# A change to a kernel

A Trainium2 kernel in raw Bass. Each change is traced through the code before it is run; then its result is given, and at the end why.

## The inputs

From the reference program:

~~~python
kernel_name = 'mk_gps_d1_gnn_r8_0f00c7'
~~~

The reference program's inputs, by name, type and shape:

~~~text
x: float32 [1250, 512]
src: int32 [20000]
dst: int32 [20000]
L0_gnn_W: float32 [512, 512]
L0_gnn_b: float32 [512]
L0_mix_Wq: float32 [512, 512]
L0_mix_bq: float32 [512]
L0_mix_Wk: float32 [512, 512]
L0_mix_bk: float32 [512]
L0_mix_Wv: float32 [512, 512]
L0_mix_bv: float32 [512]
L0_mix_Wo: float32 [512, 512]
L0_mix_bo: float32 [512]
L0_ffn_Wq: float32 [512, 512]
L0_ffn_Wgate: float32 [512, 4]
L0_ffn_Wk: float32 [512, 512]
L0_ffn_Wv: float32 [512, 512]
L0_ffn_Wb: float32 [512, 8]
L0_ffn_Wa: float32 [512, 8]
L0_ffn_A_log: float32 [8]
L0_ffn_dt_bias: float32 [8]
L0_ffn_Wg: float32 [512, 512]
L0_ffn_o_norm_weight: float32 [64]
L0_ffn_Wo: float32 [512, 512]
~~~

## The kernel

This version passes the check below. Parts that the changes do not touch are left out, as marked.

~~~python
# ... lines 1 to 3 stand in the diff
import numpy as np
N, D, H, DH = 1250, 512, 8, 64
P = 125
NT = N // P
KC = D // 128
NE = 20000
EPP = NE // P
E = 4
SLOTS = 2 * N
CL = 64
SCH = 2 * CL
NSC = -(-SLOTS // SCH)
PSLOTS = NSC * SCH
NCK = 2 * NSC
HB = H // 2
HW2 = HB * DH
QKV = 3 * HW2
WB = 4
SC = 9
NB = 2 * NT
SW = NB * SC
PLACES = SC * 128
UC = 16
LB = NT // 2
GROUPS = ((0, 5), (5, 10), (0, 4), (4, 8), (8, 10))
XR = 112
GAMMA_AT = 7
EARLY = 5
LATE = 7
LAST_ROWS = ((8, 0), (8, 1), (9, 0), (9, 1), (8, 2), (9, 2))
FEATURE_ORDER = [(t, w) for t in range(2, NT - 2) for w in range(3)] + list(LAST_ROWS)
DECAY_AT = (9, 0)
ROOTS_BEHIND = {(2, 2): 0, (3, 0): 1, (3, 2): 2, **{(t, 0): t - 1 for t in range(4, NT)}, (8, 2): 9}
DUMP = 3 * 2 * NT
MAXR = -(-NE // PLACES)
ROUND_STEPS = 10
RB = EPP // UC
FILLS = 8
OW = 126
HN = N // 2
LEVELS = 5
FLIP = 3
SEGS = [(0, 4), (4, 4), (8, 2)]
SB = 4
SR = 3
NEXT_ROWS = {2: (5, 6), 3: (7, 8), 4: (9,)}
SORT_FROM = 5
SORT_KV = 16
UNITS = KC * len(SEGS)
G_FLOOR = -110.0
BIAS_STEPS = 10
def consts():
    i = np.arange(P)
    lt = (i[:, None] < i[None, :]).astype(np.float32)
    r = np.arange(128) % CL
    row, col = r[:, None], np.arange(CL)[None, :]
    eye = (row == col).astype(np.float32)
    parts = [eye]
    for lv in range(LEVELS):
        s = 1 << lv
        off = (row // (2 * s) == col // (2 * s)) & (row // s % 2 == 1) & (col // s % 2 == 0)
        if lv >= FLIP:
# ... lines 66 to 79 left out
def gps_layer(nc, d, out):
# ... lines 81 to 85 left out
    with ctx:
# ... lines 87 to 98 left out
        with nc.sbuf_tensor("cnt_r", [128, NT * N], f32r) as cnt_r:
# ... lines 100 to 135 left out
        tB = sb("tB", [128, 2, D])
# ... lines 137 to 195 left out
        c_pos = sb("c_pos", [P, 2, NT])
        c_w = sb("c_w", [P, 2, NT])
        c_m = sb("c_m", [P, 2, NT])
        c_f = sb("c_f", [P, 2, NT])
        c_t = sb("c_t", [P, 2, NT])
        sp_t = sb("sp_t", [P, 4, NT])
        posi = sb("posi", [128, 2, NT], i32)
        gb = sb("gb", [128, NT, 2, 2 * H])
        nrm = sb("nrm", [128, 4, 2 * H])
        bet = sb("bet", [128, NCK, HB])
        bdec = sb("bdec", [128, NCK, HB])
        gtot = sb("gtot", [128, NCK, HB])
        stepT = sb("stepT", [128, 3, CL])
        headT = sb("headT", [128, 3, CL])
        gamT = sb("gamT", [128, 3, CL])
        pairs16 = sb("pairs16", [128, CL], f16)
        zpad = zeros16[0:PSLOTS - SLOTS, :].bitcast(f32)
        state = sb("state", [128, 2, HB, DH])
        sdec = big[:, 18 * D:18 * D + HW2].rearrange("p (j e) -> p j e", e=DH)
        xTu = xT[:, :, :].rearrange("p k n -> p (k n)")
        Wu = W[:, 0:4, :, :].rearrange("p w k n -> p (w k n)")
        def unit(buf, n):
            return buf[:, n * D:(n + 1) * D].rearrange("p (a n) -> p a n", n=CL)
        def half_unit(buf, n):
            return buf[:, n * D // 2:(n + 1) * D // 2].bitcast(f16).rearrange("p (a n) -> p a n", n=CL)
        tAu, tBu, tCu = (t[:, :, :].rearrange("p a n -> p (a n)") for t in (tA, tB, tC))
        ot = [big[:, s * D:(s + 1) * D].rearrange("p (c n) -> p c n", c=2) for s in range(2)]
        xnu = xn[:, :, :].rearrange("p a n -> p (a n)")
        arow = [unit(rows_all, s) for s in range(2)]
        grow = [unit(rows_all, 2 + s) for s in range(2)]
        EBS = [unit(rows_all, 4 + s) for s in range(2)]
        EB = [unit(xnu, s) for s in range(2)]
        qkn = [big[:, (10 + 2 * s) * D:(12 + 2 * s) * D] for s in range(2)]
        kp = [unit(big, 14 + s) for s in range(2)]
        vp = [unit(big, 16 + s) for s in range(2)]
        kqF = [buf[:, n * D:(n + 2) * D].rearrange("p (a w n) -> p a w n", w=2, n=CL) for buf, n in ((big, 22), (xTu, 0))]
        kF, qF = ([f[:, :, w, :] for f in kqF] for w in range(2))
        kG = [[unit(xTu, 2 + 2 * p + s) for s in range(2)] for p in range(2)]
        AT = [unit(big, 21), xTu[:, 3 * (N + 3) + 1:3 * (N + 3) + 1 + D].rearrange("p (a n) -> p a n", n=CL)]
        kD = [[unit(Wu, 2 * p + s) for s in range(2)] for p in range(2)]
        qG = [[unit(Wu, 4 + 2 * p + s) for s in range(2)] for p in range(2)]
        PT = [[unit(Wu, 8 + 2 * p + s) for s in range(2)] for p in range(2)]
        TF = [[unit(big, 8 + 11 * p + s) for s in range(2)] for p in range(2)]
        lateT = [gbp[:, :, :].rearrange("p c n -> p (c n)"), iota[:, :].bitcast(f32)] + [xT[:, k, LATE * P:N] for k in (2, 3)]
        T0, TT, RES = (unit(big, 2 + n) for n in range(3))
        RES16, FIX16 = (half_unit(big, 4 + n) for n in range(2))
        AT16 = [half_unit(tAu, s) for s in range(2)]
        B16 = [[half_unit(tAu, 2 + s) for s in range(2)], [half_unit(big, 14 + s) for s in range(2)]]
        TM = [tBu[:, s * D:(s + 1) * D].bitcast(f16).rearrange("p (a w n) -> p a w n", w=2, n=CL) for s in range(2)]
        TT16, MT16 = ([m[:, :, w, :] for m in TM] for w in range(2))
        yv = [tCu[:, c * HW2:(c + 1) * HW2].rearrange("p (j e) -> p j e", e=DH) for c in range(2)]
        zt = [tCu[:, D + c * HW2:D + (c + 1) * HW2].rearrange("p (j e) -> p j e", e=DH) for c in range(2)]
        MB, TB, TTB, DA, DB = (0, 1), (2, 4), (3, 5), 6, 7
        bank = ctx.enter_context(nc.psum_tensor("bank", [128, 8, 512], f32))
        S = {n: sem(n) for n in (
            "consts_loaded", "ident_loaded", "edges_loaded", "bias_loaded", "small_loaded",
            "eps_added", "rstd_done", "xn_done", "xT_psum", "xT_done", "iota_loaded",
            "k_psum", "relu_step", "k_exp", "k_done", "v_psum", "v_done", "kv_psum", "kv_done", "bq_ready",
            "q_psum", "q_exp", "q_done", "den_psum", "den_done", "den_stored", "share_loaded", "q_scaled", "ks_ready", "fold_psum", "fold_done",
            "h_psum", "h_done", "mix_psum", "mix_done", "filled", "onehots_done", "cells_done", "sort_oh", "sort_used", "sorted", "rounds_done", "off_psum", "round_step", "scalars", "onehots_used", "count_done", "counted", "loops_added", "deg_psum", "deg_rows_loaded", "pool_added", "deg_final", "dinv_done", "hs_done", "agg_psum", "agg_sum", "agg_done",
            "logit_psum", "gate_step", "gate_exp", "pos_psum", "pos_ready",
            "f_psum", "f_act", "ss_done", "rn_done", "rows_done",
# ... lines 258 to 264 stand in the diff
            "weighed", "mixed", "squared", "f_ms", "rooted", "f_gated", "fT_psum",
            "fT_done", "y_psum", "y_done", "ln_table", "gb_scattered", "first_scattered", "rest_scattered", "vec_order")}
        W_loaded = [sem(f"W{i}_loaded") for i in range(5)]
        gathered = [sem(f"gathered{b}") for b in range(4)]
        out_stored = [sem(f"out_stored{b}") for b in range(2)]
        arow_loaded, grow_loaded, qk_loaded, kp_loaded, vp_loaded, o_stored = (
            [sem(f"{n}{s}") for s in range(2)] for n in ("arow_loaded", "grow_loaded", "qk_loaded", "kp_loaded", "vp_loaded", "o_stored"))
        x_loaded = [sem(f"x_loaded{g}") for g in range(2)]
        block = ctx.enter_context(nc.Block())
        class Step:
            def __init__(self, eng, s, base=0):
                self.eng, self.s, self.n, self.base = eng, s, 0, base
            def __call__(self, ins):
                self.n += 1
                ins.then_inc(self.s, 1)
                self.eng.wait_ge(self.s, self.base + self.n)
        def tt3(ap):
            return ap.rearrange("p (h e) -> p h e", e=DH)
        def bc(ap, n):
            return ap.unsqueeze(2).broadcast_to([ap.shape[0], ap.shape[1], n])
        def bm(ap, n):
            return ap.unsqueeze(1).broadcast_to([ap.shape[0], n, ap.shape[1]])
        def level_count(u, lv):
            return (LEVELS - 1) * u + lv
        def m_count(u, lv):
            return (FLIP - 1) * u + lv
        def b_count(u, lv):
            return (2 * LEVELS - FLIP - 1) * u + lv + max(lv - FLIP + 1, 0)
        def feature_count(t, w):
            if w == 3:
                return 3 * NT + t + 1 if t else 7
            return 3 * (NT - 2) + 2 + LAST_ROWS.index((t, w)) if t >= NT - 2 else 3 * t + w + (1 if t < 2 else 2)
        def feature_bank(t, w):
            return (5, 2, 3, 4)[t % 4] if w == 3 else 2 + w
        def head_bank(t):
            return (DA, DB)[t - EARLY]
        def settled(eng):
            eng.wait_ge(S["filled"], FILLS)
        def got(t, c):
            return big[:, (2 + 2 * t + c) * D:(3 + 2 * t + c) * D]
        def row_tile(t):
            return big[:, t % 8 * 3 * D:(t % 8 + 1) * 3 * D]
        def sort_after_q(u):
            return SORT_KV * (NT - SORT_FROM) + SB * min(2 * u, 8 + u)
        def aggregated(t):
            return rows_all[0:P, (t - 4) * D:(t - 3) * D] if t >= 4 else (tB, tC)[t // 2][0:P, t % 2, :]
        def last_sum(dve, V, t):
            dve.wait_ge(S["y_psum"], t + 1)
            if t >= 2:
                dve.wait_ge(out_stored[t % 2], 32 * (t // 2))
            V.tensor_tensor(tC[0:P, t % 2, :], bank[0:P, 6 + t % 2, :], x_all[:, t, :], ALU.add).then_inc(S["y_done"], 1)
        @block.sync
        def _(sp):
            for n, name in enumerate(("src", "dst")):
                sp.dma_start(ei[:, n, :], d[name].rearrange("(p j) -> p j", p=P)).then_inc(S["edges_loaded"], 16)
            def load_x(t):
                for p0, p1 in ((0, XR), (XR, P)):
                    sp.dma_start(x_all[p0:p1, t, :], d["x"][t * P + p0:t * P + p1, :]).then_inc(x_loaded[t // LB], 16)
            for t in range(LB):
                load_x(t)
            sp.dma_start(ident[:, :], d["ident"]).then_inc(S["ident_loaded"], 16)
            sp.dma_start(LT[:, :], d["tri"]).then_inc(S["ident_loaded"], 16)
# ... lines 327 to 353 left out
            for s in range(NT):
                sp.wait_ge(S["count_done"], 2 * s + 2)
                sp.dma_start(deg_rows[s:s + 1, :], cnt_r[P:OW, s * N:(s + 1) * N].bitcast(f32)).then_inc(S["deg_rows_loaded"], 16)
            sp.wait_ge(S["mix_psum"], NT)
            sp.wait_ge(S["deg_psum"], 1)
            for n, name in enumerate(("L0_ffn_Wq", "L0_ffn_Wk", "L0_ffn_Wv", "L0_ffn_Wg", "L0_ffn_Wo")):
                sp.dma_start(W[:, n], d[name].rearrange("(k p) n -> p k n", p=128)).then_inc(W_loaded[n], 16)
            sp.wait_ge(S["filled"], FILLS)
            pads = qkv_slots[SLOTS:PSLOTS, :]
            for b in range(6):
                sp.dma_start(pads[:, b * HW2:(b + 1) * HW2], zpad[:, :]).then_inc(S["slot_rows_written"], 16)
            sp.dma_start(gb_slots[SLOTS:PSLOTS, :], zpad[:, 0:2 * H]).then_inc(S["slot_rows_written"], 16)
            for b in range(2):
                sp.dma_start(o_slots[PSLOTS:PSLOTS + DUMP, b * HW2:(b + 1) * HW2], zpad[:, :]).then_inc(S["slot_rows_written"], 16)
            sp.wait_ge(S["slot_rows_written"], 16 * 9)
            sp.wait_ge(S["gb_scattered"], 16 * 2 * NT)
            for b in range(2):
                q = slice(CL * b, CL * b + CL)
                sp.dma_start(gbp[q, :, :], gb_slots[0:PSLOTS, :].rearrange("(c p) n -> p c n", p=CL)).then_inc(S["gb_loaded"], 16)
            sp.wait_ge(S["rows_made"], 2)
            for rws, tile in ((step_rows, stepT), (gam_rows, gamT)):
                sp.dma_start(rws[0:256, :].rearrange("(g p) n -> p g n", p=128), tile[:, 0:2, :]).then_inc(S["slot_rows_written"], 16)
                sp.dma_start(rws[256:NCK * H, :], tile[0:64, 2, :]).then_inc(S["slot_rows_written"], 16)
            sp.wait_ge(S["slot_rows_written"], 16 * 9 + 64)
            def load_rows(dst, rws, u, loaded):
                per = rws.rearrange("(u c b j) n -> u b c (j n)", c=2, b=2, j=HB)
                for b in range(2):
                    sp.dma_start(dst[CL * b:CL * b + CL, :, :].rearrange("p (c j) n -> p c (j n)", c=2),
                                 per[u, b].partition_broadcast(CL)).then_inc(loaded, 16)
            def load_kp(u, c):
                per = qkv_slots[0:PSLOTS, D:2 * D].rearrange("(u c p) (j b n) -> u b p c j n", c=2, p=CL, b=2, n=DH)
                if u < NSC:
                    for b in range(2):
                        sp.dma_start(kp[u % 2][CL * b:CL * b + CL, c * HB:(c + 1) * HB, :], per[u, b][:, c]).then_inc(kp_loaded[u % 2], 16)
            def load_vp(u):
                per = qkv_slots[0:PSLOTS, 2 * D:3 * D].rearrange("(u c p) (b n) -> u b p c n", c=2, p=CL, b=2)
                for b in range(2):
                    sp.dma_start(vp[u % 2][CL * b:CL * b + CL, :, :].rearrange("p (c j) n -> p c (j n)", c=2),
                                 per[u, b]).then_inc(vp_loaded[u % 2], 16)
            def load_qk(u, w):
                sp.dma_start(qkn[u % 2][:, w * D:(w + 1) * D], qkv_slots[u * SCH:(u + 1) * SCH, w * D:(w + 1) * D]).then_inc(qk_loaded[u % 2], 16)
            def store_o(u):
                sp.wait_ge(S["o_done"], 2 * u + 2)
                per = o_slots[0:PSLOTS, :].rearrange("(u c p) (b n) -> u b p c n", c=2, p=CL, b=2)
                for b in range(2):
                    sp.dma_start(per[u, b], ot[u % 2][CL * b:CL * b + CL, :, :]).then_inc(o_stored[u % 2], 16)
            for s in range(2):
                load_rows(arow[s], step_rows, s, arow_loaded[s])
            for s in range(2):
                load_rows(grow[s], gam_rows, s, grow_loaded[s])
            sp.wait_ge(S["first_scattered"], 64)
            sp.wait_ge(S["rest_scattered"], 32 * (NT - 2))
            for s in range(2):
                for w in (1, 0):
                    load_qk(s, w)
            for c in range(2):
                load_kp(0, c)
            for h in range(NSC + 3):
                if h + 2 < NSC:
                    sp.wait_ge(S["eb_done"], h + 1)
                    sp.wait_ge(S["kk_psum"], h + 1)
# ... lines 415 to 421 stand in the diff
                if h + 2 < NSC:
                    sp.wait_ge(S["m_psum"], m_count(h, 1))
                    load_qk(h + 2, 0)
                if 1 <= h < NSC - 1:
                    sp.wait_ge(S["kd_done"], h)
                if 2 <= h < NSC - 1:
                    sp.wait_ge(S["s_psum"], 2 * h - 3)
                load_kp(h + 1, 0)
                if 1 <= h < NSC - 1:
                    sp.wait_ge(S["uu_psum"], h)
                load_kp(h + 1, 1)
                if h < NSC:
                    if h >= 2:
                        sp.wait_ge(S["y_ready"], 2 * h - 2)
                    load_vp(h)
                if h + 2 < NSC:
                    sp.wait_ge(S["qg_done"], h + 1)
                    load_rows(grow[h % 2], gam_rows, h + 2, grow_loaded[h % 2])
            for t in range(NT):
                sp.wait_ge(S["y_done"], t + 1)
                for p0, p1 in ((0, XR), (XR, P)):
                    sp.dma_start(out[t * P + p0:t * P + p1, :], tC[p0:p1, t % 2, :]).then_inc(out_stored[t % 2], 16)
            for b in range(2):
                sp.wait_ge(out_stored[b], 32 * NT // 2)
            for s in range(2):
                sp.wait_ge(o_stored[s], 16 * NSC)
        @block.tensor
        def _(pe):
            mm = nc.tensor.matmul
            pe.wait_ge(S["ident_loaded"], 80)
            pe.wait_ge(S["filled"], FILLS)
            def transpose_row(n, t):
                i = n * NT + t
                pe.wait_ge(S["xn_done"], i + 1)
                if i >= 2:
                    pe.wait_ge(S["xT_done"], i - 1)
                for k in range(KC):
                    last = nc.tensor.transpose(bank[:, 6 + t % 2, k * P:(k + 1) * P],
                                               (xn[0:P, t % 2, :] if n else hs[:, t, :])[:, k * 128:(k + 1) * 128], ident[0:P, 0:P])
                last.then_inc(S["xT_psum"], 1)
            def project(dst, t, w, between=None, bias=None):
                for k in range(KC):
                    last = mm(dst, xT[:, k, t * P:(t + 1) * P], W[:, w, k, :], start=(k == 0), stop=(k == KC - 1 and bias is None))
                    if between is not None:
                        between(k)
                if bias is not None:
                    pe.wait_ge(S["filled"], FILLS + 1 + BIAS_STEPS)
                    last = mm(dst, third16[:, 0:P], bias, start=False, stop=True)
                return last
            def sort_step(i):
                pe.wait_ge(S["sort_oh"], i + 1)
                mm(bank[:, 7, 0:2 * SW], oh_row[:, i // SB % SR, i % SB, :], oh_col[:, i % (SR * SB), :, :].rearrange("p a n -> p (a n)"), start=False, stop=True,
                   skip_group_check=True).then_inc(S["sort_used"], 1)
            def count_step(g, j):
                i, b0 = g * SC + j, g % 3 * 2
                if j == 0:
                    if g == 2:
                        pe.wait_ge(S["mix_done"], 7)
                    if g >= 3:
                        pe.wait_ge(S["count_done"], g - 2)
                pe.wait_ge(S["onehots_done"], i + 1)
# ... lines 483 to 700 left out
            project_rows(1, 2)
            pe.wait_ge(W_loaded[3], 32)
            pe.wait_ge(S["gate_exp"], 1)
            project_rows(0, 3)
            pe.wait_ge(S["gate_step"], 1)
            mm(bank[0:P, 1, 0:E * NT], LT[:, :], sel[:, :, :].rearrange("p e t -> p (e t)"), start=True, stop=True)
            mm(bank[0:P, 1, 64:64 + E * NT], onesq[:, :], sel[:, :, :].rearrange("p e t -> p (e t)"),
               start=True, stop=True).then_inc(S["pos_psum"], 1)
            def decay_sums():
                pe.wait_ge(S["gb_ready"], 1)
                for g in range(3):
                    c0, c1 = 16 * g, min(16 * g + 16, NCK)
                    last = nc.tensor.transpose(bank[0:(c1 - c0) * H, 6, g * CL:(g + 1) * CL], gbg[0:CL, c0 * H:c1 * H], ident[0:CL, 0:CL])
                last.then_inc(S["decay_psum"], 1)
                mm(bank[:, 7, 0:NCK * H], later, gbg[:, :], start=True, stop=True)
                mm(bank[:, 0, 0:NCK * H], alike, gbg[:, :], start=True, stop=True).then_inc(S["decay_psum"], 1)
            for t, w in FEATURE_ORDER:
                project_rows(t, w)
                if (t, w) == DECAY_AT:
                    decay_sums()
            for t in range(1, EARLY):
                project_rows(t, 3)
            pe.wait_ge(S["f_act"], feature_count(EARLY - 1, 3))
            pe.wait_ge(S["decay_exp"], 1)
            def products(b0, lhsT, rhs, start=lambda a: True):
                for a in range(8):
                    for b in range(2):
                        q = slice(CL * b, CL * b + CL)
                        last = mm(bank[q, b0, a * CL:(a + 1) * CL], lhsT[q, a, :], rhs[q, a, :], start=start(a), stop=True,
                                  skip_group_check=not start(1))
                return last
            def pair_of_banks(s, a):
                return bank[:, (TB, TTB)[a // HB][s], a % HB * 128:(a % HB + 1) * 128]
            def features(u):
                s = u % 2
                pe.wait_ge(qk_loaded[u % 2], 32 * (u // 2 + 1))
                if u >= 2:
                    pe.wait_ge(S["t_done"], u - 1)
                    pe.wait_ge(S["tt_done"], u - 1)
                for w, b0 in ((1, TB[s]), (0, TTB[s])):
                    to = bank[:, b0, :].rearrange("p (c j n) -> p c j n", c=2, j=HB)
                    for j in range(HB):
                        last = nc.tensor.transpose(to[:, :, j, :], qkn[s][:, w * D + j * 128:w * D + (j + 1) * 128], ident[:, :])
                last.then_inc(S["feat_psum"], 1)
            def key_products(u):
                s = u % 2
                pe.wait_ge(S["kF_done"], u + 1)
                pe.wait_ge(S["qF_done"], u + 1)
                for a in range(8):
                    for b in range(2):
                        q = slice(CL * b, CL * b + CL)
                        last = mm(pair_of_banks(s, a)[q, :], kF[s][q, a, :], kqF[s][q, a, :, :].rearrange("p w n -> p (w n)"), start=True, stop=True)
                last.then_inc(S["kk_psum"], 1)
            def first_m(u):
                s = u % 2
                if u >= 2:
                    pe.wait_ge(S["tf_done"], u - 1)
                pe.wait_ge(S["at16_done"], u + 1)
                pe.wait_ge(S["t16_done"], u + 1)
                products(MB[s], AT16[s], B16[0][s]).then_inc(S["m_psum"], 1)
            def first_mt(u):
# ... lines 762 to 789 stand in the diff
                pe.wait_ge(S["t_done"], u + 1)
                products(MB[s], AT[s], T0).then_inc(S["res_psum"], 1)
            def first_fix(u):
                s = u % 2
                pe.wait_ge(S["tt_done"], u + 1)
                pe.wait_ge(S["res_done"], u + 1)
                products(MB[s], RES, TT, lambda a: a == 0).then_inc(S["uu_psum"], 1)
            def second_fix(u):
                s = u % 2
                pe.wait_ge(S["uu_done"], 2 * u + 2)
                products(MB[s], RES16, FIX16, lambda a: False).then_inc(S["tf_psum"], 1)
            def old_keys(c):
                u, c2 = c // 2, c % 2
                pe.wait_ge(S["kg_done"], u + 1)
                pe.wait_ge(S["state_done"], c)
                for j in range(HB):
                    for b in range(2):
                        q = slice(CL * b, CL * b + CL)
                        last = mm(bank[q, DA, j * DH:(j + 1) * DH], kG[u // 2 % 2][u % 2][q, c2 * HB + j, :], state[q, c % 2, j, :],
                                  start=True, stop=True)
                last.then_inc(S["ks_psum"], 1)
            def solve(c):
                u, c2 = c // 2, c % 2
                pe.wait_ge(S["tf_done"], u + 1)
                pe.wait_ge(S["y_ready"], c + 1)
                if c:
                    pe.wait_ge(S["z_done"], c)
                for j in range(HB):
                    for b in range(2):
                        q = slice(CL * b, CL * b + CL)
                        last = mm(bank[q, DA, HW2 + j * DH:HW2 + (j + 1) * DH], TF[u // 2 % 2][u % 2][q, c2 * HB + j, :], yv[c % 2][q, j, :],
                                  start=True, stop=True)
                last.then_inc(S["z_psum"], 1)
            def state_part(c):
                u, c2 = c // 2, c % 2
                pe.wait_ge(S["kd_done"], u + 1)
                pe.wait_ge(S["z_done"], c + 1)
                for j in range(HB):
                    for b in range(2):
                        q = slice(CL * b, CL * b + CL)
                        last = mm(bank[q, DA, j * DH:(j + 1) * DH], kD[u // 2 % 2][u % 2][q, c2 * HB + j, :], zt[c % 2][q, j, :],
                                  start=True, stop=True)
                last.then_inc(S["s_psum"], 1)
            def out_part(c):
                u, c2 = c // 2, c % 2
                pe.wait_ge(S["qg_done"], u + 1)
                if c:
                    pe.wait_ge(S["o_done"], c)
                o0 = c % 2 * HW2
                for j in range(HB):
                    for b in range(2):
                        q = slice(CL * b, CL * b + CL)
                        mm(bank[q, DB, o0 + j * DH:o0 + (j + 1) * DH], qG[u // 2 % 2][u % 2][q, c2 * HB + j, :], state[q, c % 2, j, :],
                           start=True, stop=False)
                    for b in range(2):
                        q = slice(CL * b, CL * b + CL)
                        last = mm(bank[q, DB, o0 + j * DH:o0 + (j + 1) * DH], PT[u // 2 % 2][u % 2][q, c2 * HB + j, :], zt[c % 2][q, j, :],
                                  start=False, stop=True)
                last.then_inc(S["o_psum"], 1)
            def unit_of(stage, u, *lv):
                if 0 <= u < NSC:
                    stage(u, *lv)
# ... lines 852 to 919 left out
        def _(act):
            A = nc.scalar.activation
            def copy_tiles(t0, t1, base):
                for t in range(t0, t1):
                    act.wait_ge(S["xT_psum"], base + t + 1)
                    A(xT[:, :, t * P:(t + 1) * P], bank[:, 6 + t % 2, 0:KC * P].rearrange("p (k n) -> p k n", k=KC),
                      ACT.Copy).then_inc(S["xT_done"], 1)
            copy_tiles(0, LB, 0)
            for t in range(NT):
# ... lines 929 to 937 left out
                A(xn[0:P, t % 2, :], bank[0:P, 2 + t % 2, :], ACT.Copy).then_inc(S["v_done"], 1)
# ... lines 939 to 954 left out
            for c in range(KC):
                act.wait_ge(S["fold_psum"], c + 1)
                A(W[:, 3, c, :], bank[:, 2 + c % 2, :], ACT.Copy).then_inc(S["fold_done"], 1)
            for u in range(3, UNITS):
                q_exp(u)
            for g in range(NB):
                s, p = g // 2, g % 2
                if p:
                    act.wait_ge(S["h_psum"], s + 1)
                    A(hs[:, s, :], bank[0:P, 6, :], ACT.Copy).then_inc(S["h_done"], 1)
                act.wait_ge(S["onehots_used"], (g + 1) * SC)
                to = cnt_r[0:OW, s * N:(s + 1) * N].rearrange("p (n a) -> p n a", a=2)
                for k, (t0, n) in enumerate(HCOLS):
                    last = A(to[:, t0:t0 + n, p], bank[0:OW, g % 3 * 2 + k, 0:n], ACT.Copy)
# ... lines 969 to 986 left out
            for t in range(NT):
                A(hs_high[:, t, :], hs[:, t, :], ACT.Copy, scale=dinv[:, t:t + 1]).then_inc(S["h_done"], 1)
            copy_tiles(0, 8, NT)
            act.wait_ge(S["agg_psum"], NT)
            for w in range(2):
                feature_rows(0, w)
            copy_tiles(8, NT, NT)
            feature_rows(0, 2)
            act.wait_ge(S["gate_exp"], 1)
            A(rt[:, 0, :, 0:E], rt[:, 0, :, 0:E], ACT.Exp).then_inc(S["ln_table"], 1)
            A(rt[:, 9, 0, :], alog[:, :], ACT.Exp).then_inc(S["ln_table"], 1)
            act.wait_ge(S["gate_exp"], 2)
            A(rt[:, 1, :, :], rt[:, 1, :, :], ACT.Exp).then_inc(S["ln_table"], 1)
            A(rt[:, 2, :, :], rt[:, 2, :, :], ACT.Exp).then_inc(S["ln_table"], 1)
            act.wait_ge(S["gate_exp"], 3)
            A(rt[:, 4, :, :], rt[:, 3, :, :], ACT.Ln).then_inc(S["ln_table"], 1)
            def decays():
                act.wait_ge(S["decay_psum"], 1)
                act.wait_ge(S["step_exp"], 1)
                A(stepT[:, 0:2, :], bank[:, 6, 0:2 * CL].rearrange("p (g n) -> p g n", g=2), ACT.Exp)
                A(stepT[0:64, 2, :], bank[0:64, 6, 2 * CL:3 * CL], ACT.Exp).then_inc(S["step_exp"], 1)
                act.wait_ge(S["decay_psum"], 2)
                for b0, to in ((7, bdec), (0, gtot)):
                    for b in range(2):
                        q = slice(CL * b, CL * b + CL)
                        last = A(to[q, :, :], bank[q, b0, 0:NCK * H].rearrange("p (c b j) -> p b c j", b=2, j=HB)[:, b], ACT.Exp)
                last.then_inc(S["decay_exp"], 1)
            def row_norms(t):
                act.wait_ge(S["ss_done"], t + 1)
                A(nrm[:, t % 4, :], nrm[:, t % 4, :], ACT.Sqrt).then_inc(S["rn_done"], 1)
            act.wait_ge(S["consts_loaded"], 32)
            A(pairs16[:, :], level0T, ACT.Copy).then_inc(S["ln_table"], 1)
            for w in range(3):
                feature_rows(1, w)
            feature_rows(0, 3)
            for t, w in FEATURE_ORDER:
                feature_rows(t, w)
                if (t, w) == DECAY_AT:
                    decays()
                if (t, w) in ROOTS_BEHIND:
                    row_norms(ROOTS_BEHIND[t, w])
            for t in range(1, EARLY):
                feature_rows(t, 3)
            act.wait_ge(S["scal_done"], 1)
            for k in range(2):
                A(lateT[k][:, 0:N - LATE * P], xT[:, k, LATE * P:N], ACT.Copy)
            flat = lambda a: a.rearrange("p a n -> p (a n)")
            def key_features(u):
                s = u % 2
                act.wait_ge(S["feat_psum"], u + 1)
                if u >= 2:
                    act.wait_ge(S["kg_done"], u - 1)
                    act.wait_ge(S["qg_done"], u - 1)
                A(kF[s], bank[:, TB[s], :].rearrange("p (a n) -> p a n", n=CL), ACT.Copy).then_inc(S["kF_done"], 1)
            def query_features(u):
                s = u % 2
                A(qF[s], bank[:, TTB[s], :].rearrange("p (a n) -> p a n", n=CL), ACT.Copy).then_inc(S["qF_done"], 1)
            def keep_mt(u):
                s = u % 2
                act.wait_ge(S["tm_psum"], level_count(u, 1))
                A(MT16[s], bank[:, TB[s], :].rearrange("p (a n) -> p a n", n=CL), ACT.Copy).then_inc(S["tm_done"], 1)
            def keep_tm(u, lv):
                s = u % 2
                act.wait_ge(S["tm_psum"], level_count(u, lv + 1))
                if lv >= FLIP - 1:
                    act.wait_ge(S["b_done"], b_count(u, lv + 1) - 1)
                if lv == LEVELS - 2:
                    A(TT16[s].rearrange("p (z a) n -> p z a n", z=2),
                      bank[:, TB[s]:TTB[s] + 1, :].rearrange("p z (a w n) -> p z a w n", w=2, n=CL)[:, :, :, 0, :], ACT.Copy).then_inc(S["tm_done"], 1)
                else:
# ... lines 1057 to 1068 stand in the diff
            def keep_fix(u):
                s = u % 2
                act.wait_ge(S["uu_psum"], u + 1)
                A(FIX16, bank[:, MB[s], :].rearrange("p (a n) -> p a n", n=CL), ACT.Copy).then_inc(S["uu_done"], 1)
            def keep_z(c):
                act.wait_ge(S["z_psum"], c + 1)
                if c >= 2:
                    act.wait_ge(S["o_psum"], c - 1)
                A(flat(zt[c % 2]), bank[:, DA, HW2:2 * HW2], ACT.Copy).then_inc(S["z_done"], 1)
            def keep_o(c):
                u = c // 2
                act.wait_ge(S["o_psum"], c + 1)
                if u >= 2:
                    act.wait_ge(o_stored[u % 2], 32 * (u // 2))
                A(ot[u % 2][:, c % 2, :], bank[:, DB, c % 2 * HW2:(c % 2 + 1) * HW2], ACT.Copy).then_inc(S["o_done"], 1)
            def unit_of(stage, u, *lv):
                if 0 <= u < NSC:
                    stage(u, *lv)
            def chunk_of(stage, h, k):
                if h >= 2:
                    stage(2 * (h - 2) + k)
            def keep_gate(t, b0):
                act.wait_ge(S["f_psum"], feature_count(t, 3))
                A(hs[:, t, :].rearrange("p (b j e) -> p b j e", b=2, e=DH), by_halves(b0, P), ACT.Silu).then_inc(S["f_act"], 1)
            unit_of(key_features, 0)
            unit_of(query_features, 0)
            for t in range(EARLY, LATE):
                keep_gate(t, head_bank(t))
            for h in range(NSC + 2):
                unit_of(keep_tm, h - 1, 3)
                unit_of(keep_t, h - 1)
                if h >= 3:
                    keep_o(2 * (h - 3) + 1)
                chunk_of(keep_z, h, 0)
                unit_of(keep_mt, h)
                unit_of(keep_residual, h - 1)
                unit_of(key_features, h + 1)
                unit_of(keep_tm, h, 1)
                unit_of(query_features, h + 1)
                unit_of(keep_fix, h - 1)
                chunk_of(keep_z, h, 1)
                unit_of(keep_tm, h, 2)
                chunk_of(keep_o, h, 0)
            keep_o(NCK - 1)
            def weigh(t):
                act.wait_ge(gathered[t % 4], 32 * (t // 4 + 1))
                A(got(t, 0)[0:P, :], got(t, 0)[0:P, :], ACT.Copy, scale=c_t[:, 0, t:t + 1]).then_inc(S["weighed"], 1)
            def square(t):
                act.wait_ge(S["mixed"], t + 1)
                A(got(t, 1)[0:P, :], got(t, 0)[0:P, :], ACT.Square).then_inc(S["squared"], 1)
            def root(t):
                act.wait_ge(S["f_ms"], t + 1)
                A(nrm[0:P, t % 4, 0:H], nrm[0:P, t % 4, 0:H], ACT.Sqrt).then_inc(S["rooted"], 1)
            def keep_columns(t):
                act.wait_ge(S["fT_psum"], t + 1)
                if t >= 2:
                    act.wait_ge(S["y_psum"], t - 1)
                A(fT[:, t % 2, 0:KC * P], bank[:, 4 + t % 2, 0:KC * P], ACT.Copy).then_inc(S["fT_done"], 1)
            keep_gate(LATE, 0)
            keep_gate(LATE + 1, 1)
            weigh(0)
            keep_gate(LATE + 2, 2)
# ... lines 1131 to 1150 left out
        def _(pool):
            G = nc.gpsimd
            for buf, value in ((ones, 1.0), (onesq, 1.0), (one40, 1.0), (zeros16, 0.0), (phalf, -0.5),
                               (state, 0.0), (goes_on, 1.0), (xT[:, :, N:], 0.0)):
                G.memset(buf[tuple(slice(None) for _ in buf.shape)], value).then_inc(S["filled"], 1)
            pool.wait_ge(S["filled"], FILLS)
            G.memset(goes_on.rearrange("p (b j) -> p b j", b=NB)[:, :, 0:1], 0.0).then_inc(S["filled"], 1)
            def rstd_of(n):
                g = slice(*GROUPS[n - 1])
# ... lines 1160 to 1169 left out
            mid, low = slice(32, 64), slice(64, 96)
# ... lines 1171 to 1227 left out
            def add_eye(u):
                s = u % 2
                pool.wait_ge(S["t16_done"], u + 1)
                G.tensor_tensor(AT[s], AT[s], bm(eye64, 8), ALU.add).then_inc(S["ati_done"], 1)
# ... lines 1232 to 1287 left out
        def _(dve):
# ... lines 1289 to 1305 left out
            flat = lambda a: a.rearrange("p b j -> p (b j)")
# ... lines 1307 to 1357 left out
            step(V.tensor_tensor_scan(flat(seen), goes_on, flat(binm), 0.0, ALU.mult, ALU.add))
# ... lines 1359 to 1365 left out
            spare, dump = slice(96, 128), nrm[96:128, 0, 0:1]
# ... lines 1367 to 1633 left out
            def gates_in():
                dve.wait_ge(S["gb_loaded"], 32)
                for b in range(2):
                    last = V.tensor_copy(gbg[:, :].rearrange("p (c b j) -> p b c j", b=2, j=HB)[:, b],
                                         gbp[:, :, 0:H].rearrange("p c (j b) -> p b c j", b=2)[:, b])
                last.then_inc(S["gb_ready"], 1)
                for b in range(2):
                    q = slice(CL * b, CL * b + CL)
                    step(V.tensor_copy(bet[q, :, :], gbp[q, :, H:2 * H].rearrange("p c (j b) -> p b c j", b=2)[:, b]))
                step(V.memset(headT[:, :, :], 0.0))
            def decay_rows():
# ... lines 1645 to 1648 left out
                V.tensor_tensor_scan(flat(gamT), flat(stepT), flat(headT), 0.0, ALU.mult, ALU.add).then_inc(S["rows_made"], 1)
# ... lines 1650 to 1679 left out
            pd = lambda o: bank[:, DA, o * HW2:(o + 1) * HW2].rearrange("p (j e) -> p j e", e=DH)
            def decay_matrix(u):
# ... lines 1682 to 1684 left out
                if u >= 2:
                    dve.wait_ge(S["pt_done"], u - 1)
                V.tensor_tensor_scan(flat(EB[s]), flat(arow[s]), flat(EBS[s]), 0.0, ALU.mult, ALU.add).then_inc(S["eb_done"], 1)
            def pk(s, w):
                return bank[:, TB[s]:TTB[s] + 1, :].rearrange("p z (a w n) -> p z a w n", w=2, n=CL)[:, :, :, w, :]
# ... lines 1690 to 1695 left out
            def lower16(u):
                s = u % 2
                dve.wait_ge(S["at_done"], u + 1)
                V.tensor_tensor(AT16[s], AT[s], bm(eye64, 8), ALU.add).then_inc(S["at16_done"], 1)
            def pairs(u):
                s = u % 2
                if u >= 2:
                    dve.wait_ge(S["tt_psum"], u - 1)
                dve.wait_ge(S["at16_done"], u + 1)
                step(V.tensor_tensor(TT16[s], AT16[s], bm(pairs16[:, :], 8), ALU.mult))
                V.transpose(B16[0][s], TT16[s]).then_inc(S["t16_done"], 1)
            def scores(u):
                s = u % 2
                dve.wait_ge(S["kk_psum"], u + 1)
                V.tensor_tensor(by_bank(PT[u // 2 % 2][s]), pk(s, 1), by_bank(EB[s]), ALU.mult).then_inc(S["pt_done"], 1)
            def level_b(u, lv):
                s = u % 2
                if lv < FLIP:
                    dve.wait_ge(S["m_psum"], m_count(u, lv))
                    V.tensor_tensor(B16[lv % 2][s], pm(MB[s]), bm(level[lv], 8), ALU.mult).then_inc(S["b_done"], 1)
                else:
                    dve.wait_ge(S["tm_psum"], level_count(u, lv))
                    flipped = B16[(lv + 1) % 2][s]
                    V.tensor_tensor(by_bank(flipped), pk(s, 1), level[lv].unsqueeze(1).unsqueeze(1).broadcast_to([128, 2, HB, CL]),
                                    ALU.mult).then_inc(S["b_done"], 1)
                    dve.wait_ge(S["b_done"], b_count(u, lv) - 1)
                    V.transpose(B16[lv % 2][s], flipped).then_inc(S["b_done"], 1)
            def residual(u):
                s = u % 2
                dve.wait_ge(S["res_psum"], u + 1)
                V.tensor_tensor(RES, bm(eye64, 8), pm(MB[s]), ALU.subtract).then_inc(S["res_done"], 1)
            def second_fix(u):
                s = u % 2
                dve.wait_ge(S["tf_psum"], u + 1)
                V.tensor_tensor(TF[u // 2 % 2][s], pm(MB[s]), TT, ALU.add).then_inc(S["tf_done"], 1)
            def right_side(c):
# ... lines 1732 to 1734 left out
                V.tensor_tensor(yv[c % 2], vp[u % 2][:, c % 2 * HB:(c % 2 + 1) * HB, :], pd(0), ALU.subtract).then_inc(S["y_ready"], 1)
# ... lines 1736 to 1807 left out
def kernel(**inputs):
    import concourse.bacc as bacc
    from concourse.bass_utils import run_bass_kernel_spmd
# ... lines 1811 to 1815 left out
    a["L0_ffn_Wo"] = a["L0_ffn_Wo"].reshape(HB, 2, DH, D).transpose(1, 0, 2, 3).reshape(D, D)
# ... lines 1817 to 1827 left out
~~~

## The check

Each version is built for the chip and then run in the instruction-level simulator with its race detector on. The run must end, and the outputs must be finite and agree with the reference within bounds. A version can fail by a data race, a semaphore race, a deadlock, NaN or inf, wrong values, a read of memory that it has not written, or a refusal by the build. The simulator fills memory that was never written with NaN and refuses most reads of bytes that still belong to an earlier tile. The race detector takes semaphore waits and drains, with what follows from them, as order. Queue order serves between TensorE's matmuls and transposes, except in the row-tile case below; on another engine it does not order a compute instruction's write after an earlier compute instruction's read, whatever the distance. It also counts as data races, when nothing orders them, two engines on one PSUM bank and 32-partition quadrant, reads included; two matmuls from different row tiles of one tiling mode into one bank and quadrant; and two Pool instructions in which different Q7 cores both read or both write the same 16 partitions, the cores being counted from each operand's start partition. A wait on an engine's compute instruction covers its earlier compute instructions. Most reads of SBUF or PSUM bytes last written under another tensor's name are refused, padding included.

## Change 1, to the kernel above

~~~diff
--- before.py
+++ after.py
@@ -1,3 +1,4 @@
+import itertools
 import concourse.bass as bass
 from concourse import mybir
 from contextlib import ExitStack
@@ -258,7 +259,7 @@
             "gb_loaded", "gb_ready", "step_exp", "rows_made", "decay_psum", "decay_exp", "scal_done",
             "slot_rows_written",
             "feat_psum", "kF_done", "qF_done", "src_built", "eb_done", "ebs_done", "kk_psum", "at_done",
-            "at16_done", "ati_done", "pt_done", "t16_done", "m_psum", "b_done", "tm_psum", "tm_done", "t_psum", "tt_psum",
+            "at16_done", "ati_done", "pt_done", "t16_done", "m_psum", "b_done", "tm_psum", "tm_done", "mh_psum", "tt_psum",
             "t_done", "tt_done", "res_psum", "res_done", "uu_psum", "uu_done", "tf_psum", "tf_done",
             "kg_done", "qg_done", "kd_done", "ks_psum", "y_ready", "z_psum", "z_done", "s_psum", "sdec_done",
             "state_done", "o_psum", "o_done",
@@ -415,7 +416,7 @@
                     load_rows(arow[h % 2], step_rows, h + 2, arow_loaded[h % 2])
                     sp.wait_ge(S["feat_psum"], h + 1)
                     if h >= 1:
-                        sp.wait_ge(S["t_psum"], h)
+                        sp.wait_ge(S["tt_psum"], h)
                     load_qk(h + 2, 1)
                 if h >= 3:
                     store_o(h - 3)
@@ -762,28 +763,39 @@
                 s = u % 2
                 pe.wait_ge(S["pt_done"], u + 1)
                 products(TB[s], B16[0][s], AT16[s]).then_inc(S["tm_psum"], 1)
+            def other_half(b, c2):
+                to = (b + c2) % 2
+                return slice(CL * to, CL * to + CL)
             def level_up(u, lv):
                 s = u % 2
                 B = B16[lv % 2][s]
                 pe.wait_ge(S["b_done"], b_count(u, lv))
                 pe.wait_ge(S["tm_done"], level_count(u, lv))
+                def masks_of(c2):
+                    for i, b in itertools.product(range(HB), range(2)):
+                        a, q = c2 * HB + i, slice(CL * b, CL * b + CL)
+                        last = mm(bank[other_half(b, c2), MB[s], a * CL:(a + 1) * CL], MT16[s][q, a, :], B[q, a, :], start=True, stop=True)
+                    return last
                 if lv < FLIP - 1:
-                    products(MB[s], MT16[s], B).then_inc(S["m_psum"], 1)
-                for i in range(HB):
-                    for c2 in range(2):
-                        for b in range(2):
-                            a, to = c2 * HB + i, (b + c2) % 2 if lv >= 2 else b
-                            q = slice(CL * b, CL * b + CL)
-                            last = mm(pair_of_banks(s, a)[CL * to:CL * to + CL, :], B[q, a, :], TM[s][q, a, :, :].rearrange("p w n -> p (w n)"),
-                                      start=True, stop=True)
+                    masks_of(0).then_inc(S["mh_psum"], 1)
+                for i, c2, b in itertools.product(range(HB), range(2), range(2)):
+                    a, q = c2 * HB + i, slice(CL * b, CL * b + CL)
+                    last = mm(pair_of_banks(s, a)[other_half(b, c2), :], B[q, a, :], TM[s][q, a, :, :].rearrange("p w n -> p (w n)"),
+                              start=True, stop=True)
                 last.then_inc(S["tm_psum"], 1)
+                if lv < FLIP - 1:
+                    pe.wait_ge(S["mh_psum"], u + 1)
+                    masks_of(1).then_inc(S["m_psum"], 1)
             def last_level(u):
                 s, lv = u % 2, LEVELS - 1
                 B = B16[lv % 2][s]
                 pe.wait_ge(S["b_done"], b_count(u, lv))
                 pe.wait_ge(S["tm_done"], level_count(u, lv))
-                products(TB[s], TT16[s], B).then_inc(S["t_psum"], 1)
-                products(TTB[s], B, TT16[s]).then_inc(S["tt_psum"], 1)
+                for n, lhsT, rhs in ((0, TT16[s], B), (HW2, B, TT16[s])):
+                    for i, c2, b in itertools.product(range(HB), range(2), range(2)):
+                        a, q = c2 * HB + i, slice(CL * b, CL * b + CL)
+                        last = mm(bank[other_half(b, c2), (TB, TTB)[c2][s], n + i * CL:n + (i + 1) * CL], lhsT[q, a, :], rhs[q, a, :], start=True, stop=True)
+                last.then_inc(S["tt_psum"], 1)
             def residual(u):
                 s = u % 2
                 pe.wait_ge(S["ati_done"], u + 1)
@@ -1057,12 +1069,12 @@
                     A(TM[s].rearrange("p (z a) w n -> p z (a w n)", z=2), bank[:, TB[s]:TTB[s] + 1, :], ACT.Copy).then_inc(S["tm_done"], 1)
             def keep_t(u):
                 s = u % 2
-                act.wait_ge(S["t_psum"], u + 1)
+                both = lambda a: a.rearrange("p (z a) n -> p z (a n)", z=2)
+                act.wait_ge(S["tt_psum"], u + 1)
                 if u:
                     act.wait_ge(S["tf_done"], u)
-                A(flat(T0), bank[:, TB[s], :], ACT.Copy).then_inc(S["t_done"], 1)
-                act.wait_ge(S["tt_psum"], u + 1)
-                A(flat(TT), bank[:, TTB[s], :], ACT.Copy).then_inc(S["tt_done"], 1)
+                A(both(T0), bank[:, TB[s]:TTB[s] + 1, 0:HW2], ACT.Copy).then_inc(S["t_done"], 1)
+                A(both(TT), bank[:, TB[s]:TTB[s] + 1, HW2:2 * HW2], ACT.Copy).then_inc(S["tt_done"], 1)
             def keep_residual(u):
                 act.wait_ge(S["res_done"], u + 1)
                 A(RES16, RES, ACT.Copy).then_inc(S["uu_done"], 1)
~~~

### Trace

1. Hunks, in order.
 - An `itertools` import is added.
 - The semaphore `t_psum` is replaced by `mh_psum`.
 - SP's wait before `load_qk(h + 2, 1)` moves to `tt_psum >= h`.
 - `level_up` is rewritten. The mask products into MB[s] are split into c2=0 and c2=1. The c2=1 part goes to the other partition half and is issued after the TM products. The TM products also flip halves for c2=1 at every level.
 - `last_level` spreads T and TT over TB[s] and TTB[s] with the same flip, and increments only `tt_psum`.
 - ACT's `keep_t` waits `tt_psum` and reads 256 columns from each of the two banks for T0, then for TT.

2. Do the halves come back right? LEVELS=5 and FLIP=3, so the counts imply `level_up` at lv 1, 2 and 3, then `last_level` at 4. For c2=1 the data of half b sits as follows:
 - After lv 1 it is in half 1-b, and the masks of lv 1 are also in half 1-b. `level_b(u, 2)` forms B16[0] from `pm(MB[s])`, so B and TM agree.
 - lv 2 flips back. `level_b(u, 3)` reads `pk(s, 1)` unflipped, and TM is unflipped too.
 - lv 3 flips, and `level_b(u, 4)` reads flipped data beside the flipped TT16.
 - `last_level` flips back.
 
 Four flips cancel. The printed part of the mask construction uses `r = np.arange(128) % CL`, the same in both halves. The values are sound.

3. Layout of T. For c2=1, i=3, n=HW2=256, `n + i*CL:n + (i+1)*CL` is 448:512 of TTB[s], inside one 512-column bank. `both(T0)` gives [128, 2, 256], with z=c2 and a = c2*HB+i. `bank[:, TB[s]:TTB[s] + 1, 0:HW2]` has the same shape because TTB = TB + 1 (2,3 and 4,5). TT reads columns 256:512. Both match, and ScalarE may read PSUM.

4. Row tiles in TB and TTB. In `level_up` and `last_level`, TB gets row tile b into half b, while TTB gets row tile b into half 1-b, always. `key_products` put row tile b into half b of TTB earlier. Is that ordered against lv 1? lv 1 waits `tm_done >= 4u+1` from `keep_mt`, which waits on `first_mt`, which waits on `pt_done`, and that waits on `kk_psum`. The chain closes it. At the other end, `features(u+2)` waits `t_done` and `tt_done` at u+1, and these follow both reads.

5. Row tiles in MB[s]. `masks_of(0)` sends row tile b to half b, and `masks_of(1)` sends row tile b to half 1-b in the same bank. The PSUM page of the Trainium skill says two unsynchronised TensorE writes from different row tiles of one tiling mode into one bank and quadrant collide. Between them stands `pe.wait_ge(S["mh_psum"], u + 1)`, with one increment per unit since `lv < FLIP - 1` holds only for lv=1. For u=0 the value is 1 against a wait of 1; for u=5 it is 6 against 6. The wait is on the last c2=0 product and covers its predecessors, so this is ordered. The later `residual(u)` in MB waits `t_done`, which follows `b_done` of lv 2, which follows `m_psum`. That is ordered too.

6. Semaphore counts. `m_psum` still gets two per unit (`first_m`, then `masks_of(1)`), matching m_count(u,2)=2u+2. `tm_psum` gets four per unit and `tt_psum` one. In `keep_t`, `t_done` and `tt_done` each get one. SP's `tt_psum >= h` is reached at least as late as the old wait, and PE does not need the new `load_qk(h + 2, 1)` to finish unit h-1. No cycle is visible.

7. What does the moved `masks_of(1)` read, and who overwrites it? It reads `MT16[s][q, a, :]` and `B[q, a, :]` for a=4..7. `TT16, MT16 = ([m[:, :, w, :] for m in TM] ...)`, so MT16[s] is the w=1 part of TM[s]. The new PE order at lv=1 is:
 - `masks_of(0)`
 - sixteen TM products, the last with `then_inc(S["tm_psum"], 1)`
 - the wait on `mh_psum`
 - `masks_of(1)`, with `m_psum` on its last product

 ACT's `keep_tm(u, 1)` does `act.wait_ge(S["tm_psum"], level_count(u, 2))`, which is 4u+2: 2 for u=0, 6 for u=1. That is exactly the increment issued before `masks_of(1)`. Its next wait, on `b_done`, stands under `if lv >= FLIP - 1`, that is 1 >= 2, so it is not taken. lv=1 is not LEVELS-2=3 either, so the else branch writes all of TM[s], w=1 included: `A(TM[s].rearrange("p (z a) w n -> p z (a w n)", z=2), ...)`. This write covers MT16[s] at a=4..7 while `masks_of(1)` may still read it. Before the change the masks were issued ahead of the TM products, so the `tm_psum` wait covered their reads. Now it does not.

8. Could another ACT wait cover `masks_of(1)`? ACT's order is `keep_mt(h)`, `keep_residual(h-1)`, `key_features(h+1)`, `keep_tm(h, 1)`. Nothing there waits on `m_psum` or on `b_done` of lv 2. `keep_mt` waits for something earlier. `key_features(h+1)` waits `feat_psum`, which would help only if PE issued `features(h+1)` after `level_up(h, 1)`. `keep_residual(h-1)` would help only if `residual(h-1)` came after it. The PE unit schedule is left out. ACT handles both ahead of `keep_tm(h, 1)`, which suggests that PE issues them first. For u = NSC-1 = 19, `key_features(20)` is skipped, leaving only the residual wait. For u=0, `keep_residual(-1)` is skipped, leaving only the feature wait. Both would have to sit behind `level_up` for the write to be safe everywhere.

9. The B operand of `masks_of(1)` is B16[1][s]. Its next writers in the unit include `V.transpose(B16[lv % 2][s], flipped)` at lv=3, behind `tm_psum` of lv 2, and later `load_kp` into the same bytes, behind still later events. PE issues lv 2 after `masks_of(1)`, so those waits cover it. Only MT16 is exposed.

10. Weighing. Arithmetic, PSUM row tiles and counts hold. The one fault is a write after read in TM[s] between ACT `keep_tm(u, 1)` and PE `masks_of(1)`. It is a missing order that the detector reports whatever the timing. The reservation is the unprinted PE schedule, which could hide it only with an unlikely placement. The forecast is a data race in SBUF.

Verdict before the run: it fails with a data race (chance of passing: 13 in 100).

### Result

The version failed with a data race.

~~~text
RaceCondition: Single-core race (core 0)
WRITE(tB) without proper synchronization with prior op READ(tB) which is PE instruction #1382, but this WRITE is only synchronized with PE instructions through #1381.
Prior Instruction I-3162 :  PE Matmult wait:S[mh_psum]>=1 out=[dt.float32@bank_set+262400:[[4096, 64], [1, 64]]] in=[dt.float16@big_set+7424:[[25000, 64], [1, 64]], dt.float16@tB_set+576:[[2048, 64], [1, 64]]] start_tensor_calc=True stop_tensor_calc=True tile_size=(64, 64) tile_position=(0, 64) 
Current Instruction I-10014 : ACT Activation wait:S[tm_psum]>=2 out=[dt.float16@tB_set:[[2048, 128], [1, 1024]]] in=[dt.float32@bank_set+1024:[[4096, 128], [1, 1024]], 0, 1, 0] func=ActivationFunctionType.Copy  update:S[tm_done]++1
~~~

## Trying a fix

Step 7 found this. PE #1382, at `tB_set+576` (MT16[0], a=4) with `tile_position=(0, 64)`, is the first `masks_of(1)` product; ACT's `tm_psum>=2` covers only #1381. `keep_tm(u, 1)` needs `m_psum`, which keeps the split and its late issue.

~~~diff
--- before.py
+++ after.py
@@ -1063,4 +1063,6 @@
                 if lv >= FLIP - 1:
                     act.wait_ge(S["b_done"], b_count(u, lv + 1) - 1)
+                else:
+                    act.wait_ge(S["m_psum"], m_count(u, lv + 1))
                 if lv == LEVELS - 2:
                     A(TT16[s].rearrange("p (z a) n -> p z a n", z=2),
~~~

`m_count(u, 2)` is 2u+2, the increment on the last `masks_of(1)` product, so all MT16 reads precede the overwrite. `level_b(u, 2)` already waits for this count. PE needs nothing further from ACT between the two increments, so no cycle arises. At lv 2 and 3 no mask products are issued and the old `b_done` branch stays. The remaining risk is a second fault in the flipped halves or in left-out lines. Chance of passing: 87 in 100.

The patched version passed the check.

The pass confirms the order that the `else` wait supplies at lv 1; it does not show which units were exposed, and the patched version was not run on a chip. The patch cures the fault and keeps the change's split, flips and layout. It gives up the overlap of `keep_tm(u, 1)` with `masks_of(1)`, even for the w=0 part and a = 0 to 3, which those products do not read.

## Why change 1 failed

The deciding rule is in the check's statement and the message: a wait on an engine's compute instruction covers that instruction and its earlier compute instructions. Before the change all mask products preceded the `tm_psum` increment of lv 1, and that protected `MT16[s]`. A chip would be exposed as well (not run): the Trainium skill's architecture page calls unsynced concurrent access to the same memory a real hazard, and ACT may replace weights PE has yet to load.

The trace in hindsight. Step 7 decided it. Step 9 is false in "`load_kp` into the same bytes": `B16[1]` is `half_unit(big, 14 + s)`, starting at column 14·512/2 = 3584 and ending at 4096, while `kp` is `unit(big, 14 + s)`, starting at 7168. Its conclusion for the transpose at lv 3 does not need that claim. Step 8 rested on the left-out PE schedule and guessed what it suggests; the message settles it for u=0, and other units are not named. The counts 4u+2, 2u+2 and sixteen products recount as written, and the patched version relies on the second of them.

To carry over. When matmuls are moved behind a semaphore increment, list every engine that waits on that increment, directly or through another engine. Check whether it overwrites an operand the moved matmuls still read, and if so whether another wait covers those reads.
